# A change to a kernel

A Trainium2 kernel in raw Bass for eight cores. Each change is traced through the code before it is run; then its result is given, and at the end why.

## The inputs

From the reference program:

~~~python
kernel_name = 'mk_seq_postln_d1_jaxref_1024_578cf6'
def setup_inputs(seed: int = 0):
    np.random.seed(seed)
    _w = jnp.asarray
    def _L0_attn_setup():
        import jax, jax.numpy as jnp
        import numpy as np
        import math
        BATCH, L, D_IN, N_STATE, D_OUT = (16, 2048, 1024, 1024, 1024)
        INIT_SCALE = 0.5
        CLAMP = 1000000.0
        LN_EPS = 1e-05
        key = jax.random.key(seed)
        ku, ka, kb, kc = jax.random.split(key, 4)
        u = jax.random.normal(ku, (BATCH, L, D_IN), dtype=jnp.float32)
        A_diag = jax.random.normal(ka, (N_STATE,), dtype=jnp.float32) * 0.1
        Bmat = jax.random.normal(kb, (N_STATE, D_IN), dtype=jnp.float32) * (INIT_SCALE / math.sqrt(D_IN))
        Cmat = jax.random.normal(kc, (D_OUT, N_STATE), dtype=jnp.float32) * (INIT_SCALE / math.sqrt(D_IN))
        Dmat = jnp.zeros((D_OUT, D_IN), dtype=jnp.float32)
        h0 = jnp.zeros((N_STATE,), dtype=jnp.float32)
        ln_gamma = jnp.ones((D_OUT,), dtype=jnp.float32)
        ln_beta = jnp.zeros((D_OUT,), dtype=jnp.float32)
        return {'u': u, 'A_diag': A_diag, 'Bmat': Bmat, 'Cmat': Cmat, 'Dmat': Dmat, 'h0': h0, 'ln_gamma': ln_gamma, 'ln_beta': ln_beta}
    _L0_attn_in = _L0_attn_setup()
    def _L0_ffn_setup():
        import jax, jax.numpy as jnp
        import numpy as np
        B, T, H = (2, 2048, 1024)
        I = 4096
        HEADS = 4
        RET = 128
        NUM_EXPERTS = 4096
        NUM_KEYS = 64
        K = 8
        key = jax.random.key(seed)
        ks = jax.random.split(key, 7)
        return {'hidden_states': jax.random.normal(ks[0], (B, T, H), jnp.float32), 'W_up': jax.random.normal(ks[1], (I, H), jnp.float32) * 0.02, 'W_down': jax.random.normal(ks[2], (H, I), jnp.float32) * 0.02, 'W_q': jax.random.normal(ks[3], (HEADS * RET, H), jnp.float32) * 0.02, 'keys': jax.random.normal(ks[4], (HEADS, NUM_KEYS, 2, RET // 2), jnp.float32) * 0.02, 'down_embed': jax.random.normal(ks[5], (NUM_EXPERTS, H), jnp.float32) * 0.02, 'up_embed': jax.random.normal(ks[6], (NUM_EXPERTS, H), jnp.float32) * 0.02}
    _L0_ffn_in = _L0_ffn_setup()
    _d = {
        "L0_attn_u": _L0_attn_in["u"],
        "L0_attn_A_diag": _L0_attn_in["A_diag"],
        "L0_attn_Bmat": _L0_attn_in["Bmat"],
        "L0_attn_Cmat": _L0_attn_in["Cmat"],
        "L0_attn_Dmat": _L0_attn_in["Dmat"],
        "L0_attn_h0": _L0_attn_in["h0"],
        "L0_attn_ln_gamma": _L0_attn_in["ln_gamma"],
        "L0_attn_ln_beta": _L0_attn_in["ln_beta"],
        "L0_ffn_W_up": _L0_ffn_in["W_up"],
        "L0_ffn_W_down": _L0_ffn_in["W_down"],
        "L0_ffn_W_q": _L0_ffn_in["W_q"],
        "L0_ffn_keys": _L0_ffn_in["keys"],
        "L0_ffn_down_embed": _L0_ffn_in["down_embed"],
        "L0_ffn_up_embed": _L0_ffn_in["up_embed"],
    }
    _x0 = _d["L0_attn_u"]
    _d["L0_attn_u"] = jax.random.normal(jax.random.fold_in(jax.random.key(seed), 1), (4, 4096, 1024), dtype=_x0.dtype)
    del _x0
    return _d
~~~

## The kernel

This version passes the check below. Parts that the changes do not touch are left out, as marked.

~~~python
import numpy as np
from contextlib import ExitStack
import concourse.bass as bass
import concourse.mybir as mybir
from concourse.bass_utils import run_bass_kernel_spmd
F32 = mybir.dt.float32
BF16 = mybir.dt.bfloat16
U16 = mybir.dt.uint16
AF = mybir.ActivationFunctionType
ALU = mybir.AluOpType
AX = mybir.AxisListType
D = 1024
T = 2048
CH = 512
NCH = T // CH
NT = T // 128
KC = D // 128
E = 4096
HEADS = 4
NR = 4
NCY = NR * NCH
EPS = 1e-5
CLAMP = 1e6
XS = 60000.0
LN_XS = float(np.log(60000.0))
LN_TOP = float(np.log(65000.0))
def build_nc():
    nc = bass.Bass("TRN2", target_bir_lowering=False, dynamic_dma_scratch_size=16384)
    dt = lambda n, s, d_, k: nc.dram_tensor(n, s, d_, kind=k).ap()
    u_own = dt("u_own", [NCH, 128, KC * CH], F32, "ExternalInput")
    u_pre = dt("u_pre", [NCH, 128, KC * CH], F32, "ExternalInput")
    u_tok = dt("u_tok", [T, D], F32, "ExternalInput")
    selv = dt("selv", [128, 1], F32, "ExternalInput")
# ... lines 34 to 50 left out
    xy_h = dt("xy_h", [NT, 128, 1024], U16, "Internal")
    ctx = ExitStack()
    sb = lambda n, s, d_: ctx.enter_context(nc.sbuf_tensor(n, s, d_))
    sem = lambda n: ctx.enter_context(nc.semaphore(n))
    arena = sb("arena", [128, 205 * 512], BF16)
    def at(kb, cols, d_):
        size = 4 if d_ == F32 else 2
        lo = int(kb * 512)
        ap = arena[:, lo:lo + cols * size // 2]
        return ap if d_ == BF16 else ap.bitcast(d_)
    acc = [at(4 * i, D, F32) for i in range(NT)]
    wg, wu, wd, we = (at(64 + 16 * i, KC * D, BF16) for i in range(4))
    bmt_s, cmt_s, dmt_s = wu, wd, we
    wq_s = at(56, 4 * D, BF16)
    keys_s = at(52, 512, BF16)
    x1T = [at(128, 4 * D, BF16), at(154, 4 * D, BF16)]
    u_first = [at(8 * g, KC * CH, BF16) for g in range(NCH)]
    u_slot = [at(136, KC * CH, BF16), at(144, KC * CH, BF16), at(56, KC * CH, BF16)]
    uT = u_first + [u_slot[1], u_slot[0], u_slot[2], u_slot[1]]
    xs = [at(152 + 8 * i, KC * CH, BF16) for i in range(2)]
    gam, bet = at(168, D, F32), at(172, D, F32)
    utk = at(176, D, F32)
# ... lines 73 to 83 left out
    junk = at(203, D, BF16)
    xyo_x, xyo_y, xyo_t = xyo[:, 0:512], xyo[:, 512:768].bitcast(BF16), xyo[:, 768:1024]
    bn2 = [at(200 + i / 16, 12, F32) for i in range(2)]
    xy = [at(136 + 2 * i, 1024, U16) for i in range(3)]
    gbuf = [at(142 + 2 * i, 1024, BF16) for i in range(6)]
    mw = [at(162 + 8 * i, 4096, BF16) for i in range(2)]
    hs = at(178, KC * CH, BF16)
    stok = [at(203 - 2 * i, 1024, BF16) for i in range(2)]
    sT = [at(186 + 2 * i, 1024, BF16) for i in range(6)]
    junk2 = at(198, 1024, BF16)
    a_fm = sb("a_fm", [128, KC], F32)
    h0_fm = sb("h0_fm", [128, KC], F32)
    h02_fm = sb("h02_fm", [128, KC], F32)
    spa = sb("spa", [128, KC], F32)
    selv_sb = sb("selv_sb", [128, 1], F32)
    id_b = sb("id_b", [128, 128], BF16)
    mhalf = sb("mhalf", [128, 1], F32)
    init2 = sb("init2", [128, KC], F32)
    st = [sb("st%d" % i, [128, 16], F32) for i in range(2)]
    st2 = [sb("st2%d" % i, [128, 16], F32) for i in range(4)]
    ps = [ctx.enter_context(nc.psum_tensor("ps%d" % i, [128, 512], F32)) for i in range(7)]
    ptr = ctx.enter_context(nc.psum_tensor("ptr", [128, 1024], BF16))
    pre_bank = [ps[0], ps[1], ps[2], ps[3]]
    s_vec, s_gb, s_id, s_wq, s_keys = sem("s_vec"), sem("s_gb"), sem("s_id"), sem("s_wq"), sem("s_keys")
    s_bmt = [sem("s_bmt%d" % i) for i in range(4)]
    s_cmt, s_dmt = sem("s_cmt"), sem("s_dmt")
    s_uT = [sem("s_uT%d" % g) for g in range(2 * NCH)]
    s_utk, s_softplus = sem("s_utk"), sem("s_softplus")
    s_bu, s_scan, s_init2 = sem("s_bu"), sem("s_scan"), sem("s_init2")
    s_fold, s_wk = sem("s_fold"), sem("s_wk")
    s_y, s_gelu, s_sq, s_ln, s_x1b, s_x1 = (sem("s_y"), sem("s_gelu"), sem("s_sq"), sem("s_ln"),
                                            sem("s_x1b"), sem("s_x1"))
    s_tr, s_trev, s_sims, s_c1, s_ex, s_x2, s_c2 = (sem("s_tr"), sem("s_trev"), sem("s_sims"), sem("s_c1"),
                                                    sem("s_ex"), sem("s_x2"), sem("s_c2"))
    s_x1st = [sem("s_x1st0"), sem("s_x1st1")]
    s_xyst = sem("s_xyst")
    s_wg = [sem("s_wg0"), sem("s_wg1")]
    s_wu = [sem("s_wu0"), sem("s_wu1")]
    s_wd = [sem("s_wd0"), sem("s_wd1")]
    s_we = [sem("s_we0"), sem("s_we1")]
    s_x1T = [sem("s_x1T0"), sem("s_x1T1")]
    s_xy = [sem("s_xy%d" % i) for i in range(3)]
    s_g, s_gev, s_up, s_h, s_outp, s_acc = (sem("s_g"), sem("s_gev"), sem("s_up"), sem("s_h"),
                                            sem("s_outp"), sem("s_acc"))
    s_mask, s_arg, s_silu, s_pair, s_stok, s_str, s_sT = (sem("s_mask"), sem("s_arg"), sem("s_silu"), sem("s_pair"),
                                                          sem("s_stok"), sem("s_str"), sem("s_sT"))
    s_ln2, s_fin, s_out = sem("s_ln2"), sem("s_fin"), sem("s_out")
    s_mhalf, s_first, s_second, s_ls, s_root2, s_ls2, s_small2 = (
        sem("s_mhalf"), sem("s_first"), sem("s_second"), sem("s_ls"), sem("s_root2"), sem("s_ls2"), sem("s_small2"))
    half = lambda w, h: w[:, h * KC * 512:(h + 1) * KC * 512]
    blk = lambda g, n: g * KC + n + 1
    def next_blocks(i):
        return (2 * (i % 4), 2 * (i % 4) + 1) if i // 4 + 1 < NCH else ()
    y_bank = lambda i, h: ps[2 + (2 * i + h) % 3]
    sim_bank = lambda i: ps[{NT - 2: 4, NT - 1: 5}.get(i, 5 + i % 2)]
    def out_order(n):
        if n in (3, 7, 11):
            return [(t, h) for h in range(2) for t in range(4)]
        return [(t, h) for t in range(4) for h in range(2)]
    def out_after(q):
        n = q // 4
        return n * 8 + max(k for k, (t, h) in enumerate(out_order(n)) if t == q % 4) + 1
    block_ = nc.Block()
    block = block_.__enter__()
    def sync_all(sp):
        for dst, src in ((a_fm[:], afmv), (h0_fm[:], h0fm), (h02_fm[:], h0v2), (selv_sb[:], selv)):
# ... lines 150 to 153 left out
        for i in range(NT):
# ... lines 155 to 159 left out
            if i == 8:
                sp.wait_ge(s_x1st[0], 32)
                sp.wait_ge(s_x1st[1], 32)
                load_x1T(sp, 0)
            if i >= 5:
                store_xy(sp, i - 5)
            if i == 14:
                sp.wait_ge(s_y, 8)
                load_xy(sp, 0)
                load_xy(sp, 1)
                load_xy(sp, 2)
        sp.wait_ge(s_y, NT)
        load_x1T(sp, 1)
        for i in range(NT - 5, NT):
            if i >= NT - 3:
                store_x1t(sp, i)
            store_xy(sp, i)
        for n in range(NCY):
            if n + 1 < NCY:
                if n > 0:
                    sp.wait_ge(s_up, n * 8)
                    load_x1T(sp, n + 1)
            for t in range(4):
                q = 4 * n + t + 3
                if q < 4 * NCY:
                    sp.wait_ge(s_arg, q - 2)
                    load_xy(sp, q)
    def store_x1t(sp, i):
        sp.wait_ge(s_trev, i + 1)
        sp.dma_start(x1t_h[i], stage[i % 2]).then_inc(s_x1st[i % 2], 16)
    def store_xy(sp, i):
        sp.wait_ge(s_c2, 3 * (i + 1))
        sp.wait_ge(s_x2, i + 1)
        sp.dma_start(xy_h[i], xyo).then_inc(s_xyst, 16)
    def load_x1T(sp, n):
        c = n % NCH
        sp.dma_start(x1T[n % 2].rearrange("p (t c) -> p t c", t=4),
                     x1t_h[4 * c:4 * c + 4].rearrange("t p c -> p t c")).then_inc(s_x1T[n % 2], 16)
    def load_xy(sp, q):
        if q < NT:
            sp.wait_ge(s_xyst, 16 * (q + 1))
        sp.dma_start(xy[q % 3], xy_h[(q // 4 % NCH) * 4 + q % 4]).then_inc(s_xy[q % 3], 16)
    def load_uT(g, i):
        u = u_pre if i < NCH else u_own
        g.dma_start(uT[i], u[i % NCH]).then_inc(s_uT[i], 16)
    def load_bmt(g, j):
        g.dma_start(bmt_s[:, j * KC * 256:(j + 1) * KC * 256], bmt[j]).then_inc(s_bmt[j], 16)
    def load_half(g, dst, src, r, h, sems):
        g.dma_start(half(dst, h), src[2 * r + h]).then_inc(sems[h], 16)
    def pool_all(g):
        load_bmt(g, 0)
# ... lines 211 to 219 left out
        load_uT(g, NCH + 1)
        g.dma_start(id_b[:], identm).then_inc(s_id, 16)
        for h in range(2):
            load_half(g, wg, det, 0, h, s_wg)
# ... lines 224 to 226 left out
        for i in range(NT):
# ... lines 228 to 233 left out
            if i == 12:
                g.wait_ge(s_bu, blk(7, KC - 1))
                for h in range(2):
                    load_half(g, wu, wupt, 0, h, s_wu)
            if i + 1 < NT:
                pool_first(g, i + 1)
# ... lines 240 to 244 left out
        for r in range(1, NR):
# ... lines 246 to 250 left out
            for h in range(2):
                load_half(g, wu, wupt, r, h, s_wu)
            for h in range(2):
                g.wait_ge(s_outp, (n - 1) * 8 + 4 * (h + 1))
                load_half(g, wd, wdnt, r, h, s_wd)
                load_half(g, we, uem, r, h, s_we)
        for i in range(NT):
            if i < 12:
                pool_small2(g, i)
            else:
                s = st2[i % 4]
                g.wait_ge(s_ln2, 4 * (i - 12) + 3)
# ... lines 263 to 268 left out
    def store_out(g, i):
        g.wait_ge(s_fin, i + 1)
        g.dma_start(out_h[i * 128:(i + 1) * 128, :], acc[i]).then_inc(s_out, 16)
    def pool_first(g, i):
        b = 4 * i
        s = st[i % 2]
        g.wait_ge(s_sq, i + 1)
        g.tensor_scalar(s[:, 3:4], s[:, 0:1], s[:, 1:2], 1.0 / D, ALU.add, ALU.mult).then_inc(s_first, 1)
        g.wait_ge(s_first, b + 1)
        g.tensor_scalar(s[:, 4:5], s[:, 3:4], s[:, 3:4], s[:, 2:3], ALU.mult, ALU.subtract).then_inc(s_first, 1)
        g.wait_ge(s_first, b + 2)
        g.tensor_scalar(s[:, 4:5], s[:, 4:5], -1.0, EPS, ALU.mult, ALU.add).then_inc(s_first, 1)
        g.wait_ge(s_first, b + 3)
        g.tensor_tensor(s[:, 5:6], s[:, 4:5], mhalf[:], ALU.pow).then_inc(s_first, 1)
# ... lines 283 to 310 left out
    def pe_bu(t, g, n, bank):
        if n == 0:
            t.wait_ge(s_uT[g], 16)
        if g == 0 and n % 2 == 0:
            t.wait_ge(s_bmt[n // 2], 16)
        for kc in range(KC):
            m = t.matmul(bank[:], bmt_s[:, (n // 2) * KC * 256 + kc * 256 + (n % 2) * 128:][:, 0:128],
                         uT[g][:, kc * CH:(kc + 1) * CH], start=(kc == 0), stop=(kc == KC - 1))
        m.then_inc(s_bu, 1)
    def pe_own_bu(t, c, n):
        t.wait_ge(s_scan, blk(NCH + c, n) - 2)
        pe_bu(t, NCH + c, n, ps[n % 2])
    def pe_y_half(t, i, h):
        c = i // 4
        o = (i % 4) * 128
        bank = y_bank(i, h)
        if 2 * i + h >= 3:
            t.wait_ge(s_gelu, 2 * i + h - 2)
        if i == 0:
            t.wait_ge(s_dmt, 16)
        for kc in range(KC):
            t.matmul(bank[:], uT[NCH + c][:, kc * CH + o: kc * CH + o + 128],
                     dmt_s[:, kc * D + h * 512: kc * D + (h + 1) * 512], start=(kc == 0), stop=False)
        if i == 0:
            t.wait_ge(s_cmt, 16)
        if i % 4 == 0:
            t.wait_ge(s_scan, blk(NCH + c, KC - 1))
        for n in range(KC):
            m = t.matmul(bank[:], xs[c % 2][:, n * CH + o: n * CH + o + 128],
                         cmt_s[:, n * D + h * 512: n * D + (h + 1) * 512], start=False, stop=(n == KC - 1))
        if h == 1:
            m.then_inc(s_y, 1)
    def pe_fold(t):
        t.wait_ge(s_wq, 16)
        t.wait_ge(s_keys, 16)
        for kc in range(KC):
            bank = ps[6] if kc % 2 == 0 else ps[5]
            if kc >= 2:
                t.wait_ge(s_wk, kc - 1)
            for jb in range(8):
                m = t.matmul(bank[:, jb * 64:(jb + 1) * 64],
                             wq_s[:, (jb // 2) * D + kc * 128:(jb // 2) * D + (kc + 1) * 128],
                             keys_s[:, jb * 64:(jb + 1) * 64], start=True, stop=True)
            m.then_inc(s_fold, 1)
    def pe_tr(t, i):
        t.wait_ge(s_x1b, i + 1)
        if i == 0:
            t.wait_ge(s_id, 16)
        else:
            t.wait_ge(s_trev, i)
        for k in range(KC):
            m = t.transpose(ptr[:, k * 128:(k + 1) * 128], x1b[i % 2][:, k * 128:(k + 1) * 128], id_b[:])
        m.then_inc(s_tr, 1)
    def pe_sims(t, i):
        t.wait_ge(s_trev, i + 1)
        if i == 0:
            t.wait_ge(s_wk, KC)
        elif i == NT - 2:
            t.wait_ge(s_gelu, 2 * NT)
        elif i == NT - 1:
            t.wait_ge(s_c1, 6 * (NT - 3))
        elif i >= 2:
            t.wait_ge(s_c1, 6 * (i - 1))
        for kc in range(KC):
            m = t.matmul(sim_bank(i)[:], stage[i % 2][:, kc * 128:(kc + 1) * 128], wk[:, kc * 512:(kc + 1) * 512],
                         start=(kc == 0), stop=(kc == KC - 1))
        m.then_inc(s_sims, 1)
    def pe_g(t, n, tt):
        q = 4 * n + tt
        if tt == 0:
            t.wait_ge(s_x1T[n % 2], 16 * (n // 2 + 1))
        for h in range(2):
            if q == 0:
                t.wait_ge(s_scan, blk(7, KC - 1))
            else:
                t.wait_ge(s_gev, 2 * q + h - 1)
            if tt == 0 and n % NCH == 0:
                t.wait_ge(s_wg[h], 16 * (n // NCH + 1))
            for kc in range(KC):
                m = t.matmul(ps[h][:], x1T[n % 2][:, tt * D + kc * 128: tt * D + (kc + 1) * 128],
                             half(wg, h)[:, kc * 512:(kc + 1) * 512], start=(kc == 0), stop=(kc == KC - 1))
            m.then_inc(s_g, 1)
    def pe_up(t, n, i):
        if n % NCH == 0 and i % 4 == 0:
            t.wait_ge(s_wu[i // 4], 16 * (n // NCH + 1))
        if n > 0 or i >= 2:
            t.wait_ge(s_h, n * 8 + i - 1)
        else:
            t.wait_ge(s_gelu, 2 * (NT - 1) + i + 1)
        rhs = x1T[n % 2].rearrange("p (t k c) -> p k t c", t=4, k=KC)
        for kc in range(KC):
            m = t.matmul(ps[2 + i % 2][:], half(wu, i // 4)[:, kc * 512 + (i % 4) * 128: kc * 512 + (i % 4 + 1) * 128], rhs[:, kc],
                         start=(kc == 0), stop=(kc == KC - 1))
        m.then_inc(s_up, 1)
    def pe_out(t, n, k):
        tt, h = out_order(n)[k]
        idx = n * 8 + k
        bank = ps[4 + idx % 3]
        if k == 0:
            t.wait_ge(s_h, (n + 1) * 8)
        if n % NCH == 0:
            t.wait_ge(s_wd[h], 16 * (n // NCH + 1))
            t.wait_ge(s_we[h], 16 * (n // NCH + 1))
        if idx == 0:
            t.wait_ge(s_gelu, 2 * NT)
            t.wait_ge(s_c1, 6 * NT)
        elif idx >= 3:
            t.wait_ge(s_acc, idx - 2)
        for ic in range(KC):
            t.matmul(bank[:], hs[:, ic * CH + tt * 128: ic * CH + (tt + 1) * 128],
                     half(wd, h)[:, ic * 512:(ic + 1) * 512], start=(ic == 0), stop=False)
        t.wait_ge(s_sT, 4 * n + tt + 1)
        for ec in range(KC):
            m = t.matmul(bank[:], sT[(4 * n + tt) % 6][:, ec * 128:(ec + 1) * 128],
                         half(we, h)[:, ec * 512:(ec + 1) * 512], start=False, stop=(ec == KC - 1))
        m.then_inc(s_outp, 1)
    def pe_str(t, q):
        t.wait_ge(s_stok, q + 1)
        if q == 0:
            t.wait_ge(s_trev, NT)
        else:
            t.wait_ge(s_sT, q)
        for ec in range(KC):
            m = t.transpose(ptr[:, ec * 128:(ec + 1) * 128], stok[q % 2][:, ec * 128:(ec + 1) * 128], id_b[:])
        m.then_inc(s_str, 1)
    def tensor_all(t):
        for g in range(NCH):
            for n in range(KC):
                k = g * KC + n
                if k >= 4:
                    t.wait_ge(s_scan, k - 3)
                pe_bu(t, g, n, pre_bank[n % 4])
        for n in range(KC):
            if n == 0:
                t.wait_ge(s_scan, blk(NCH - 1, KC - 1))
            pe_own_bu(t, 0, n)
        for i in range(NT):
            blocks = next_blocks(i)
            pe_y_half(t, i, 0)
            if blocks:
                pe_own_bu(t, i // 4 + 1, blocks[0])
            pe_y_half(t, i, 1)
            if blocks:
                pe_own_bu(t, i // 4 + 1, blocks[1])
            if i == 0:
                pe_fold(t)
            if i >= 2:
                pe_tr(t, i - 2)
            if i >= 3:
                pe_sims(t, i - 3)
        pe_g(t, 0, 0)
        pe_tr(t, NT - 2)
        pe_sims(t, NT - 3)
        pe_g(t, 0, 1)
        pe_sims(t, NT - 2)
        pe_g(t, 0, 2)
        pe_g(t, 0, 3)
        pe_up(t, 0, 0)
        pe_tr(t, NT - 1)
        pe_up(t, 0, 1)
        pe_sims(t, NT - 1)
        pe_up(t, 0, 2)
        for i in range(3, 8):
            pe_up(t, 0, i)
        pe_g(t, 1, 0)
        pe_g(t, 1, 1)
        pe_str(t, 0)
        pe_out(t, 0, 0)
        pe_out(t, 0, 1)
        pe_g(t, 1, 2)
        pe_str(t, 1)
        pe_out(t, 0, 2)
        pe_out(t, 0, 3)
        pe_g(t, 1, 3)
        pe_str(t, 2)
        pe_out(t, 0, 4)
        pe_out(t, 0, 5)
        pe_str(t, 3)
        pe_out(t, 0, 6)
        pe_out(t, 0, 7)
        for i in range(8):
            pe_up(t, 1, i)
            if i == 5:
                pe_str(t, 4)
        pe_g(t, 2, 0)
        pe_str(t, 5)
        for tt in range(1, 4):
            pe_g(t, 2, tt)
        for k in range(8):
            pe_out(t, 1, k)
            if k == 1:
                pe_str(t, 6)
            if k == 4:
                pe_str(t, 7)
        pe_ups(t, 2)
        for n in range(3, NCY):
            pe_g(t, n, 0)
            pe_g(t, n, 1)
            pe_str(t, 4 * n - 2)
            pe_g(t, n, 2)
            pe_g(t, n, 3)
            for k in range(8):
                pe_out(t, n - 1, k)
                if k == 1:
                    pe_str(t, 4 * n - 1)
            pe_ups(t, n)
        pe_str(t, 4 * NCY - 2)
        for k in range(8):
            pe_out(t, NCY - 1, k)
            if k == 3:
                pe_str(t, 4 * NCY - 1)
    def pe_ups(t, n):
        for i in range(8):
            pe_up(t, n, i)
            if i == 1:
                pe_str(t, 4 * n)
            if i == 5:
                pe_str(t, 4 * n + 1)
    def act_gelu(sc, i):
        for h in range(2):
            if h == 0:
                sc.wait_ge(s_y, i + 1)
            sc.activation(acc[i][:, h * 512:(h + 1) * 512], y_bank(i, h)[:], AF.Gelu,
                          accum_out=st[i % 2][:, h:h + 1]).then_inc(s_gelu, 1)
        sc.wait_ge(s_gelu, 2 * i + 2)
        if i >= 2:
            sc.wait_ge(s_ls, 2 * (i - 1))
        sc.activation(junk, acc[i], AF.Square, scale=1.0 / 32.0,
                      accum_out=st[i % 2][:, 2:3]).then_inc(s_sq, 1)
    def act_norm(sc, i):
        sc.wait_ge(s_second, 5 * (i + 1))
        if i >= 2:
            sc.wait_ge(s_tr, i - 1)
        sc.activation(x1b[i % 2], acc[i], AF.Identity, bias=st[i % 2][:, 7:8], scale=st[i % 2][:, 6:7]).then_inc(s_x1b, 1)
        sc.activation(acc[i], acc[i], AF.Identity, bias=st[i % 2][:, 7:8], scale=st[i % 2][:, 6:7]).then_inc(s_x1, 1)
    def act_stat(sc, i):
        sc.wait_ge(s_ln, 4 * (i + 1))
        sc.wait_ge(s_sq, min(i + 2, NT))
        sc.activation(junk, acc[i], AF.Identity, accum_out=st[i % 2][:, 10:11]).then_inc(s_ls, 1)
        sc.wait_ge(s_ls, 2 * i + 1)
        sc.activation(junk, acc[i], AF.Square, scale=1.0 / 32.0, accum_out=st[i % 2][:, 11:12]).then_inc(s_ls, 1)
    def act_trev(sc, i):
        sc.wait_ge(s_tr, i + 1)
        if i >= 2:
            sc.wait_ge(s_x1st[i % 2], 16 * (i // 2))
            sc.wait_ge(s_sims, i - 1)
        sc.activation(stage[i % 2], ptr[:], AF.Copy).then_inc(s_trev, 1)
    def act_exp(sc, i):
        sc.wait_ge(s_c1, 6 * (i + 1))
        sc.activation(ex, ex, AF.Exp).then_inc(s_ex, 1)
        sc.wait_ge(s_ex, i + 1)
        if i > 0:
            sc.wait_ge(s_xyst, 16 * i)
        src = ex[:, 0:256].rearrange("p (h i) -> p i h", h=HEADS)
        sc.activation(xyo_x.rearrange("p (i h b) -> p i h b", h=HEADS, b=2),
                      src[:, :, :, None].to_broadcast([128, 64, HEADS, 2]), AF.Copy, scale=XS).then_inc(s_x2, 1)
    def act_gev(sc, n, tt):
        q = 4 * n + tt
        if q >= 6:
            sc.wait_ge(s_arg, q - 5)
        for h in range(2):
            sc.wait_ge(s_g, 2 * q + h + 1)
            sc.activation(gbuf[q % 6][:, h * 512:(h + 1) * 512], ps[h][:], AF.Copy).then_inc(s_gev, 1)
    def act_silu(sc, q):
        sc.wait_ge(s_arg, q + 1)
        sc.activation(mw[q % 2], mw[q % 2], AF.Silu, scale=1.0 / XS).then_inc(s_silu, 1)
    def act_h(sc, n, i):
        sc.wait_ge(s_up, n * 8 + i + 1)
        sc.activation(hs[:, i * CH:(i + 1) * CH], ps[2 + i % 2][:], AF.Silu).then_inc(s_h, 1)
    def act_sT(sc, q):
        sc.wait_ge(s_str, q + 1)
        if q >= 6:
            sc.wait_ge(s_outp, out_after(q - 6))
        elif q == 0:
            sc.wait_ge(s_x1st[0], 16 * 8)
            sc.wait_ge(s_x1st[1], 16 * 8)
        sc.activation(sT[q % 6], ptr[:], AF.Copy).then_inc(s_sT, 1)
    def act_stat2(sc, n, tt):
        i = 4 * (n % NCH) + tt
        s = st2[tt]
        sc.wait_ge(s_acc, n * 8 + 2 * tt + 2)
        if i > 0:
            sc.wait_ge(s_ls2, 2 * i)
        sc.activation(junk2, acc[i], AF.Identity, accum_out=s[:, 10:11]).then_inc(s_ls2, 1)
        sc.wait_ge(s_ls2, 2 * i + 1)
        sc.activation(junk2, acc[i], AF.Square, scale=1.0 / 32.0, accum_out=s[:, 11:12]).then_inc(s_ls2, 1)
    def act_fin(sc, i):
        s = st2[i % 4]
        if i < 12:
            sc.wait_ge(s_small2, 5 * (i + 1))
        else:
            sc.wait_ge(s_ln2, 4 * (i - 12 + 1))
        sc.activation(acc[i], acc[i], AF.Identity, bias=s[:, 7:8], scale=s[:, 6:7]).then_inc(s_fin, 1)
    def scalar_all(sc):
        sc.wait_ge(s_vec, 64)
        sc.activation(spa[:], a_fm[:], AF.Exp).then_inc(s_softplus, 1)
        sc.wait_ge(s_softplus, 2)
        sc.activation(spa[:], spa[:], AF.Ln).then_inc(s_softplus, 1)
        for i in range(NT):
            act_gelu(sc, i)
            if i == 0:
                for kc in range(KC):
                    sc.wait_ge(s_fold, kc + 1)
                    sc.activation(wk[:, kc * 512:(kc + 1) * 512], (ps[6] if kc % 2 == 0 else ps[5])[:],
                                  AF.Copy).then_inc(s_wk, 1)
            if i >= 1:
                act_stat(sc, i - 1)
# ... lines 618 to 625 left out
        act_trev(sc, NT - 2)
        act_gev(sc, 0, 1)
        act_exp(sc, NT - 4)
        act_norm(sc, NT - 1)
        act_gev(sc, 0, 2)
        act_exp(sc, NT - 3)
        act_gev(sc, 0, 3)
        act_trev(sc, NT - 1)
        sc.wait_ge(s_sims, NT)
        act_h(sc, 0, 0)
        act_h(sc, 0, 1)
        act_exp(sc, NT - 2)
        for i in range(2, 6):
            act_h(sc, 0, i)
        act_exp(sc, NT - 1)
        act_h(sc, 0, 6)
        act_h(sc, 0, 7)
        act_gev(sc, 1, 0)
        act_gev(sc, 1, 1)
        act_silu(sc, 0)
        act_sT(sc, 0)
        act_silu(sc, 1)
        act_gev(sc, 1, 2)
        act_sT(sc, 1)
        act_silu(sc, 2)
        act_gev(sc, 1, 3)
        act_sT(sc, 2)
        act_silu(sc, 3)
        act_sT(sc, 3)
        act_silu(sc, 4)
        for i in range(8):
            act_h(sc, 1, i)
            if i == 5:
                act_sT(sc, 4)
        act_silu(sc, 5)
        act_gev(sc, 2, 0)
        act_sT(sc, 5)
        act_gev(sc, 2, 1)
        act_gev(sc, 2, 2)
        act_silu(sc, 6)
        act_gev(sc, 2, 3)
        act_sT(sc, 6)
        act_silu(sc, 7)
        act_sT(sc, 7)
        act_silu(sc, 8)
        for i in range(8):
            act_h(sc, 2, i)
            if i == 1:
                act_sT(sc, 8)
            if i == 2:
                act_silu(sc, 9)
            if i == 5:
                act_sT(sc, 9)
        for n in range(3, NCY):
            act_cycle(sc, n)
        act_sT(sc, 4 * NCY - 2)
        act_fin(sc, NT - 6)
        act_sT(sc, 4 * NCY - 1)
        act_fin(sc, NT - 5)
        for tt in range(4):
            act_fin(sc, NT - 4 + tt)
    def act_cycle(sc, n):
        q = 4 * n
        done = 4 * ((n - 1) % NCH)
        last = n - 1 >= (NR - 1) * NCH
        act_gev(sc, n, 0)
        if n == 3:
            act_silu(sc, q - 2)
        act_gev(sc, n, 1)
        act_sT(sc, q - 2)
        act_gev(sc, n, 2)
        act_gev(sc, n, 3)
        if n == 3:
            act_silu(sc, q - 1)
        act_silu(sc, q)
        if last and done > 0:
            act_fin(sc, done - 2)
        act_sT(sc, q - 1)
        if last:
            act_stat2(sc, n - 1, 0)
        act_silu(sc, q + 1)
        if last and done > 0:
            act_fin(sc, done - 1)
        if last:
            act_stat2(sc, n - 1, 1)
            act_stat2(sc, n - 1, 2)
        if n > 3:
            act_silu(sc, q + 2)
        if last:
            act_fin(sc, done)
            act_stat2(sc, n - 1, 3)
        for i in range(8):
            act_h(sc, n, i)
            if i == 1:
                act_sT(sc, q)
            if i == 3 and n == 3:
                act_silu(sc, q + 2)
            if i == 5:
                act_sT(sc, q + 1)
                if last:
                    act_fin(sc, done + 1)
                if n > 3:
                    act_silu(sc, q + 3)
        if n == 3:
            act_silu(sc, q + 3)
    def dve_scan(v, g, n, bank):
        v.wait_ge(s_bu, blk(g, n))
        if g == 0:
            initial = h0_fm[:, n:n + 1]
        elif g == NCH:
            initial = init2[:, n:n + 1]
        else:
            initial = xs[(g - 1) % 2][:, (n + 1) * CH - 1:(n + 1) * CH]
            v.wait_ge(s_scan, blk(g - 1, n))
        v.tensor_tensor_scan(xs[g % 2][:, n * CH:(n + 1) * CH], a_fm[:, n:n + 1].to_broadcast([128, CH]), bank[:],
                             initial, ALU.mult, ALU.add).then_inc(s_scan, 1)
    def dve_own_scan(v, c, n):
        if n == 0 and c >= 2:
            v.wait_ge(s_y, 4 * (c - 1))
        dve_scan(v, NCH + c, n, ps[n % 2])
    def dve_norm(v, i):
        b = 4 * i
# ... lines 748 to 760 left out
    def dve_c1(v, i):
# ... lines 762 to 767 left out
        r8v = r8.rearrange("p (h a) -> p h a", h=HEADS)
        v.wait_ge(s_sims, i + 1)
        for jb in range(8):
            m = v.max(out=mx8[:, jb * 8:(jb + 1) * 8], in_=psim[:, jb * 64:(jb + 1) * 64])
# ... lines 772 to 808 left out
    def dve_select(v, n, tt):
        q = 4 * n + tt
        i0 = (n // NCH) * 16
        v.wait_ge(s_xy[q % 3], 16 * (q // 3 + 1))
        x2 = xy[q % 3][:, i0 * 8:(i0 + 16) * 8].rearrange("p (i h b) -> p i h b", h=HEADS, b=2)
        th = xy[q % 3][:, 768:1024].rearrange("p (h a b) -> p h a b", h=HEADS, b=2)
        m5 = mw[q % 2].rearrange("p (i h a b) -> p i h a b", h=HEADS, a=32, b=2)
        for h in range(HEADS):
            m = v.tensor_tensor(m5[:, :, h], x2[:, :, h][:, :, None, :].to_broadcast([128, 16, 32, 2]),
                                th[:, h][:, None].to_broadcast([128, 16, 32, 2]), ALU.is_ge)
        m.then_inc(s_mask, 1)
    def dve_first(v, n, tt):
        q = 4 * n + tt
        i0 = (n // NCH) * 16
        x2 = xy[q % 3][:, i0 * 8:(i0 + 16) * 8].rearrange("p (k b) -> p k b", b=2)
        m4 = mw[q % 2].rearrange("p (k a b) -> p k a b", a=32, b=2)
        v.wait_ge(s_mask, 3 * q + 1)
        v.tensor_tensor(m4, m4, x2[:, :, None, :].to_broadcast([128, 64, 32, 2]), ALU.mult).then_inc(s_mask, 1)
    def dve_second(v, n, tt):
        q = 4 * n + tt
        y = xy[q % 3][:, 512:768].bitcast(BF16)
        m3 = mw[q % 2].rearrange("p (i k) -> p i k", k=256)
        v.wait_ge(s_mask, 3 * q + 2)
        v.tensor_tensor(m3, m3, y[:, None, :].to_broadcast([128, 16, 256]), ALU.mult).then_inc(s_mask, 1)
    def dve_arg(v, n, tt):
        q = 4 * n + tt
        g3 = gbuf[q % 6].rearrange("p (i j) -> p i j", j=64)
        m4 = mw[q % 2].rearrange("p (i h j) -> p i h j", h=HEADS, j=64)
        v.wait_ge(s_gev, 2 * q + 2)
        v.wait_ge(s_mask, 3 * q + 3)
        v.tensor_tensor(m4, m4, g3[:, :, None, :].to_broadcast([128, 16, HEADS, 64]), ALU.mult).then_inc(s_arg, 1)
    def dve_sum(v, q):
        m3 = mw[q % 2].rearrange("p (i k) -> p i k", k=256)
        v.wait_ge(s_silu, q + 1)
        v.tensor_tensor(m3[:, :, 0:128], m3[:, :, 0:128], m3[:, :, 128:256], ALU.add).then_inc(s_pair, 1)
        if q >= 2:
            v.wait_ge(s_str, q - 1)
        elif q == 1:
            v.wait_ge(s_xyst, 16 * NT)
        else:
            v.wait_ge(s_ls, 2 * NT)
        v.wait_ge(s_pair, q + 1)
        v.tensor_tensor(stok[q % 2].rearrange("p (i j) -> p i j", j=64), m3[:, :, 0:64], m3[:, :, 64:128],
                        ALU.add).then_inc(s_stok, 1)
    def dve_acc(v, n, k):
        tt, h = out_order(n)[k]
        idx = n * 8 + k
        a = acc[4 * (n % NCH) + tt][:, h * 512:(h + 1) * 512]
        v.wait_ge(s_outp, idx + 1)
        if n < NCH:
            v.wait_ge(s_x1, NT)
        else:
            v.wait_ge(s_acc, (n - NCH + 1) * 8)
        v.tensor_tensor(a, a, ps[4 + idx % 3][:], ALU.add).then_inc(s_acc, 1)
        if n == NCY - 1 and h == 1:
            dve_stats2(v, n, tt)
    def dve_stats2(v, n, tt):
# ... lines 866 to 878 left out
    def vector_all(v):
# ... lines 880 to 887 left out
        v.wait_ge(s_scan, blk(NCH - 1, KC - 1))
        last = xs[(NCH - 1) % 2].rearrange("p (n c) -> p n c", n=KC)[:, :, CH - 1]
        v.scalar_tensor_tensor(init2[:], last, selv_sb[:, 0:1], h02_fm[:], ALU.mult, ALU.add).then_inc(s_init2, 1)
        v.wait_ge(s_init2, 1)
# ... lines 892 to 919 left out
        dve_gates(v, 2, 3, None, ())
        for n in range(3, NCY):
            first = 0 if n == 3 else 1
            for tt in range(4):
                k = 4 * (tt - first)
                dve_gates(v, n, tt, n - 1, range(k, k + 4) if 0 <= k < 8 else ())
        dve_sum(v, 4 * NCY - 1)
        for k in range(8):
            dve_acc(v, NCY - 1, k)
    def dve_gates(v, n, tt, n_out, ks):
        q = 4 * n + tt
# ... lines 931 to 941 left out
        if ks:
            dve_acc(v, n_out, ks[0] if late else ks[2])
        dve_arg(v, n, tt)
        if ks:
            dve_acc(v, n_out, ks[1] if late else ks[3])
    block.sync(sync_all)
    block.gpsimd(pool_all)
# ... lines 949 to 951 left out
    block_.__exit__(None, None, None)
    return nc, ctx
def shard_inputs(inputs):
    f32 = lambda x: np.ascontiguousarray(np.asarray(x, dtype=np.float32))
    u = f32(inputs["L0_attn_u"])
    Bm = f32(inputs["L0_attn_Bmat"])
    Cm = f32(inputs["L0_attn_Cmat"])
    Dm = f32(inputs["L0_attn_Dmat"])
    A = f32(inputs["L0_attn_A_diag"])
# ... lines 961 to 968 left out
    ue = f32(inputs["L0_ffn_up_embed"])
    fm = lambda v: np.ascontiguousarray(v.reshape(KC, 128).T)
    kp = np.zeros((128, 512), np.float32)
    for p in range(2):
# ... lines 973 to 976 left out
    def by_parts(w, cols):
        k = w.shape[0] // 128
        return np.ascontiguousarray(w.reshape(k, 128, -1, cols).transpose(2, 1, 0, 3).reshape(-1, 128, k * cols))
    def by_ranges(w):
        return np.concatenate([by_parts(w[r * 1024:(r + 1) * 1024], 512) for r in range(NR)])
# ... lines 982 to 989 left out
    }
    zeros_u = np.zeros((NCH, 128, KC * CH), np.float32)
    zkc = np.zeros((128, KC), np.float32)
    in_maps = []
    for c in range(8):
        b, half = c // 2, c % 2
        m = dict(shared)
        m["u_tok"] = np.ascontiguousarray(u[b, half * T:(half + 1) * T])
        m["u_own"] = by_parts(m["u_tok"].T, CH)
        m["u_pre"] = by_parts(u[b, :T].T, CH) if half else zeros_u
        m["selv"] = np.full((128, 1), float(half), np.float32)
        m["h0v2"] = zkc if half else fm(h0)
        in_maps.append(m)
    return in_maps
def kernel(**inputs):
    in_maps = shard_inputs(inputs)
    nc, ctx = build_nc()
    ctx.close()
    res = run_bass_kernel_spmd(nc, in_maps, core_ids=list(range(8)))
    out = np.zeros((4, 4096, D), np.float32)
    for c in range(8):
        b, half = c // 2, c % 2
        out[b, half * T:(half + 1) * T] = np.asarray(res.results[c]["out"])
    return out
~~~

## The check

Each version is built for the chip and then run in the instruction-level simulator with its race detector on. The run must end, and the outputs must be finite and agree with the reference within bounds. A version can fail by a data race, a semaphore race, a deadlock, NaN or inf, wrong values, a read of memory that it has not written, or a refusal by the build. The simulator fills memory that was never written with NaN and refuses most reads of bytes that still belong to an earlier tile. The race detector takes semaphore waits and drains, with what follows from them, as order. Queue order serves between TensorE's matmuls and transposes, except in the row-tile case below; on another engine it does not order a compute instruction's write after an earlier compute instruction's read, whatever the distance. It also counts as data races, when nothing orders them, two engines on one PSUM bank and 32-partition quadrant, reads included; two matmuls from different row tiles of one tiling mode into one bank and quadrant; and two Pool instructions in which different Q7 cores both read or both write the same 16 partitions, the cores being counted from each operand's start partition. A wait on an engine's compute instruction covers its earlier compute instructions. Most reads of SBUF or PSUM bytes last written under another tensor's name are refused, padding included.

## Change 1, to the kernel above

~~~diff
--- before.py
+++ after.py
@@ -101,8 +101,9 @@
     init2 = sb("init2", [128, KC], F32)
     st = [sb("st%d" % i, [128, 16], F32) for i in range(2)]
     st2 = [sb("st2%d" % i, [128, 16], F32) for i in range(4)]
-    ps = [ctx.enter_context(nc.psum_tensor("ps%d" % i, [128, 512], F32)) for i in range(7)]
-    ptr = ctx.enter_context(nc.psum_tensor("ptr", [128, 1024], BF16))
+    ps = [ctx.enter_context(nc.psum_tensor("ps%d" % i, [128, 512], F32)) for i in range(8)]
+    ptr = ps[7][:].bitcast(BF16)
+    up_bank = lambda idx: ps[(2, 3, 7)[idx % 3]]
     pre_bank = [ps[0], ps[1], ps[2], ps[3]]
     s_vec, s_gb, s_id, s_wq, s_keys = sem("s_vec"), sem("s_gb"), sem("s_id"), sem("s_wq"), sem("s_keys")
     s_bmt = [sem("s_bmt%d" % i) for i in range(4)]
@@ -125,8 +126,9 @@
     s_xy = [sem("s_xy%d" % i) for i in range(3)]
     s_g, s_gev, s_up, s_h, s_outp, s_acc = (sem("s_g"), sem("s_gev"), sem("s_up"), sem("s_h"),
                                             sem("s_outp"), sem("s_acc"))
-    s_mask, s_arg, s_silu, s_pair, s_stok, s_str, s_sT = (sem("s_mask"), sem("s_arg"), sem("s_silu"), sem("s_pair"),
-                                                          sem("s_stok"), sem("s_str"), sem("s_sT"))
+    s_mask, s_arg, s_silu, s_pair, s_stok = (sem("s_mask"), sem("s_arg"), sem("s_silu"), sem("s_pair"),
+                                                  sem("s_stok"))
+    s_sT = [sem("s_sT%d" % i) for i in range(6)]
     s_ln2, s_fin, s_out = sem("s_ln2"), sem("s_fin"), sem("s_out")
     s_mhalf, s_first, s_second, s_ls, s_root2, s_ls2, s_small2 = (
         sem("s_mhalf"), sem("s_first"), sem("s_second"), sem("s_ls"), sem("s_root2"), sem("s_ls2"), sem("s_small2"))
@@ -180,13 +182,25 @@
                     sp.wait_ge(s_up, n * 8)
                     load_x1T(sp, n + 1)
             for t in range(4):
-                q = 4 * n + t + 3
-                if q < 4 * NCY:
-                    sp.wait_ge(s_arg, q - 2)
-                    load_xy(sp, q)
+                q = 4 * n + t
+                if q > 0:
+                    transpose_gates(sp, q - 1)
+                if q + 3 < 4 * NCY:
+                    sp.wait_ge(s_arg, q + 1)
+                    load_xy(sp, q + 3)
+        transpose_gates(sp, 4 * NCY - 1)
     def store_x1t(sp, i):
         sp.wait_ge(s_trev, i + 1)
         sp.dma_start(x1t_h[i], stage[i % 2]).then_inc(s_x1st[i % 2], 16)
+    def transpose_gates(sp, q):
+        sp.wait_ge(s_stok, q + 1)
+        if q >= 6:
+            sp.wait_ge(s_outp, out_after(q - 6))
+        elif q == 0:
+            sp.wait_ge(s_x1st[0], 16 * 8)
+            sp.wait_ge(s_x1st[1], 16 * 8)
+            sp.wait_ge(s_sims, NT)
+        sp.dma_start_transpose(sT[q % 6].rearrange("p (k c) -> p k c", k=KC), stok[q % 2]).then_inc(s_sT[q % 6], 16)
     def store_xy(sp, i):
         sp.wait_ge(s_c2, 3 * (i + 1))
         sp.wait_ge(s_x2, i + 1)
@@ -393,13 +407,16 @@
     def pe_up(t, n, i):
         if n % NCH == 0 and i % 4 == 0:
             t.wait_ge(s_wu[i // 4], 16 * (n // NCH + 1))
-        if n > 0 or i >= 2:
-            t.wait_ge(s_h, n * 8 + i - 1)
+        idx = n * 8 + i
+        if idx >= 3:
+            t.wait_ge(s_h, idx - 2)
+        elif idx < 2:
+            t.wait_ge(s_gelu, 2 * (NT - 1) + i + 1)
         else:
-            t.wait_ge(s_gelu, 2 * (NT - 1) + i + 1)
+            t.wait_ge(s_trev, NT)
         rhs = x1T[n % 2].rearrange("p (t k c) -> p k t c", t=4, k=KC)
         for kc in range(KC):
-            m = t.matmul(ps[2 + i % 2][:], half(wu, i // 4)[:, kc * 512 + (i % 4) * 128: kc * 512 + (i % 4 + 1) * 128], rhs[:, kc],
+            m = t.matmul(up_bank(idx)[:], half(wu, i // 4)[:, kc * 512 + (i % 4) * 128: kc * 512 + (i % 4 + 1) * 128], rhs[:, kc],
                          start=(kc == 0), stop=(kc == KC - 1))
         m.then_inc(s_up, 1)
     def pe_out(t, n, k):
@@ -419,20 +436,11 @@
         for ic in range(KC):
             t.matmul(bank[:], hs[:, ic * CH + tt * 128: ic * CH + (tt + 1) * 128],
                      half(wd, h)[:, ic * 512:(ic + 1) * 512], start=(ic == 0), stop=False)
-        t.wait_ge(s_sT, 4 * n + tt + 1)
+        t.wait_ge(s_sT[(4 * n + tt) % 6], 16 * ((4 * n + tt) // 6 + 1))
         for ec in range(KC):
             m = t.matmul(bank[:], sT[(4 * n + tt) % 6][:, ec * 128:(ec + 1) * 128],
                          half(we, h)[:, ec * 512:(ec + 1) * 512], start=False, stop=(ec == KC - 1))
         m.then_inc(s_outp, 1)
-    def pe_str(t, q):
-        t.wait_ge(s_stok, q + 1)
-        if q == 0:
-            t.wait_ge(s_trev, NT)
-        else:
-            t.wait_ge(s_sT, q)
-        for ec in range(KC):
-            m = t.transpose(ptr[:, ec * 128:(ec + 1) * 128], stok[q % 2][:, ec * 128:(ec + 1) * 128], id_b[:])
-        m.then_inc(s_str, 1)
     def tensor_all(t):
         for g in range(NCH):
             for n in range(KC):
@@ -474,58 +482,22 @@
             pe_up(t, 0, i)
         pe_g(t, 1, 0)
         pe_g(t, 1, 1)
-        pe_str(t, 0)
-        pe_out(t, 0, 0)
-        pe_out(t, 0, 1)
-        pe_g(t, 1, 2)
-        pe_str(t, 1)
-        pe_out(t, 0, 2)
-        pe_out(t, 0, 3)
-        pe_g(t, 1, 3)
-        pe_str(t, 2)
-        pe_out(t, 0, 4)
-        pe_out(t, 0, 5)
-        pe_str(t, 3)
-        pe_out(t, 0, 6)
-        pe_out(t, 0, 7)
+        for tt in range(4):
+            if tt < 2:
+                pe_g(t, 1, 2 + tt)
+            pe_out(t, 0, 2 * tt)
+            pe_out(t, 0, 2 * tt + 1)
         for i in range(8):
             pe_up(t, 1, i)
-            if i == 5:
-                pe_str(t, 4)
-        pe_g(t, 2, 0)
-        pe_str(t, 5)
-        for tt in range(1, 4):
-            pe_g(t, 2, tt)
-        for k in range(8):
-            pe_out(t, 1, k)
-            if k == 1:
-                pe_str(t, 6)
-            if k == 4:
-                pe_str(t, 7)
-        pe_ups(t, 2)
-        for n in range(3, NCY):
-            pe_g(t, n, 0)
-            pe_g(t, n, 1)
-            pe_str(t, 4 * n - 2)
-            pe_g(t, n, 2)
-            pe_g(t, n, 3)
+        for n in range(2, NCY):
+            for tt in range(4):
+                pe_g(t, n, tt)
             for k in range(8):
                 pe_out(t, n - 1, k)
-                if k == 1:
-                    pe_str(t, 4 * n - 1)
-            pe_ups(t, n)
-        pe_str(t, 4 * NCY - 2)
+            for i in range(8):
+                pe_up(t, n, i)
         for k in range(8):
             pe_out(t, NCY - 1, k)
-            if k == 3:
-                pe_str(t, 4 * NCY - 1)
-    def pe_ups(t, n):
-        for i in range(8):
-            pe_up(t, n, i)
-            if i == 1:
-                pe_str(t, 4 * n)
-            if i == 5:
-                pe_str(t, 4 * n + 1)
     def act_gelu(sc, i):
         for h in range(2):
             if h == 0:
@@ -576,15 +548,7 @@
         sc.activation(mw[q % 2], mw[q % 2], AF.Silu, scale=1.0 / XS).then_inc(s_silu, 1)
     def act_h(sc, n, i):
         sc.wait_ge(s_up, n * 8 + i + 1)
-        sc.activation(hs[:, i * CH:(i + 1) * CH], ps[2 + i % 2][:], AF.Silu).then_inc(s_h, 1)
-    def act_sT(sc, q):
-        sc.wait_ge(s_str, q + 1)
-        if q >= 6:
-            sc.wait_ge(s_outp, out_after(q - 6))
-        elif q == 0:
-            sc.wait_ge(s_x1st[0], 16 * 8)
-            sc.wait_ge(s_x1st[1], 16 * 8)
-        sc.activation(sT[q % 6], ptr[:], AF.Copy).then_inc(s_sT, 1)
+        sc.activation(hs[:, i * CH:(i + 1) * CH], up_bank(n * 8 + i)[:], AF.Silu).then_inc(s_h, 1)
     def act_stat2(sc, n, tt):
         i = 4 * (n % NCH) + tt
         s = st2[tt]
@@ -643,44 +607,29 @@
         act_gev(sc, 1, 0)
         act_gev(sc, 1, 1)
         act_silu(sc, 0)
-        act_sT(sc, 0)
         act_silu(sc, 1)
         act_gev(sc, 1, 2)
-        act_sT(sc, 1)
         act_silu(sc, 2)
         act_gev(sc, 1, 3)
-        act_sT(sc, 2)
         act_silu(sc, 3)
-        act_sT(sc, 3)
         act_silu(sc, 4)
         for i in range(8):
             act_h(sc, 1, i)
-            if i == 5:
-                act_sT(sc, 4)
         act_silu(sc, 5)
         act_gev(sc, 2, 0)
-        act_sT(sc, 5)
         act_gev(sc, 2, 1)
         act_gev(sc, 2, 2)
         act_silu(sc, 6)
         act_gev(sc, 2, 3)
-        act_sT(sc, 6)
         act_silu(sc, 7)
-        act_sT(sc, 7)
         act_silu(sc, 8)
         for i in range(8):
             act_h(sc, 2, i)
-            if i == 1:
-                act_sT(sc, 8)
             if i == 2:
                 act_silu(sc, 9)
-            if i == 5:
-                act_sT(sc, 9)
         for n in range(3, NCY):
             act_cycle(sc, n)
-        act_sT(sc, 4 * NCY - 2)
         act_fin(sc, NT - 6)
-        act_sT(sc, 4 * NCY - 1)
         act_fin(sc, NT - 5)
         for tt in range(4):
             act_fin(sc, NT - 4 + tt)
@@ -692,7 +641,6 @@
         if n == 3:
             act_silu(sc, q - 2)
         act_gev(sc, n, 1)
-        act_sT(sc, q - 2)
         act_gev(sc, n, 2)
         act_gev(sc, n, 3)
         if n == 3:
@@ -700,7 +648,6 @@
         act_silu(sc, q)
         if last and done > 0:
             act_fin(sc, done - 2)
-        act_sT(sc, q - 1)
         if last:
             act_stat2(sc, n - 1, 0)
         act_silu(sc, q + 1)
@@ -716,12 +663,8 @@
             act_stat2(sc, n - 1, 3)
         for i in range(8):
             act_h(sc, n, i)
-            if i == 1:
-                act_sT(sc, q)
             if i == 3 and n == 3:
                 act_silu(sc, q + 2)
-            if i == 5:
-                act_sT(sc, q + 1)
                 if last:
                     act_fin(sc, done + 1)
                 if n > 3:
@@ -842,7 +785,7 @@
         v.wait_ge(s_silu, q + 1)
         v.tensor_tensor(m3[:, :, 0:128], m3[:, :, 0:128], m3[:, :, 128:256], ALU.add).then_inc(s_pair, 1)
         if q >= 2:
-            v.wait_ge(s_str, q - 1)
+            v.wait_ge(s_sT[(q - 2) % 6], 16 * ((q - 2) // 6 + 1))
         elif q == 1:
             v.wait_ge(s_xyst, 16 * NT)
         else:
~~~

### Trace

1. The hunks in order.
- PSUM: `ps` grows to 8 tensors, `ptr = ps[7][:].bitcast(BF16)`, and `up_bank` rotates banks 2, 3, 7.
- Semaphores: `s_str` goes; `s_sT` becomes six.
- `sync_all`: `transpose_gates(sp, q - 1)` enters the tail loop, with one more call after it. The new function reads `stok[q % 2]` and writes `sT[q % 6]`.
- `pe_up`: new waits and bank. `pe_out`: waits on `s_sT[...]`. `pe_str` and its calls go; the loops of `tensor_all` are rewritten.
- `act_h`: new bank. `act_sT` and its calls go, including two inside the last loop of `act_cycle`.
- `dve_sum`: waits on `s_sT` in place of `s_str`.

2. PSUM space. Seven fp32 tensors of 2 KiB and one bf16 `ptr` of 2 KiB become eight of 2 KiB, which is 8 banks of 2 KiB per partition, the whole of PSUM. `ptr` is now a view under the name `ps7`, so the bytes that `pe_tr` writes and `act_trev` reads keep one tensor name. Space closes.

3. Up banks. idx 0 takes ps[2], 1 takes ps[3], 2 takes ps[7], 3 takes ps[2] again.
- idx 0 waits `s_gelu` 31. `y_bank(15, 0)` is ps[2 + 30 % 3] = ps[2], read by gelu number 31.
- idx 1 waits 32, and `y_bank(15, 1)` is ps[3], read by gelu number 32.
- idx 2 waits `s_trev` 16, the last read of `ptr`; `pe_tr(t, NT - 1)` stands before `pe_up(t, 0, 1)`.
- idx 3 waits `s_h` 1, the read of idx 0. idx 127, the last, waits `s_h` 125, the read of idx 124, and 127 % 3 = 124 % 3 = 1.
No bank is reused before its reader ends, and no gate transpose uses ps[7] any more.

4. Is the DMA transpose legal? Source and destination are bf16 in SBUF with 128 partitions, and it is issued from SP. The Trainium skill's DMA page asks for a 2-byte dtype, an SBUF destination, a partition count that is a multiple of 16, and HWDGE; all hold. `sT` starts at KiB offsets from 186, so 32-byte alignment holds. The view `p (k c)` with k = 8 gives element [p, k, c] from source row c, column k * 128 + p, the layout that eight 128×128 transposes gave. All transposes sit on one stream, SP. How the builder treats this call is not shown, so a small risk remains.

5. Order of `stok` and `sT`.
- Transpose q waits `s_stok` q + 1. `dve_sum(q)` for q ≥ 2 waits `s_sT[(q - 2) % 6]` at 16 * ((q - 2) // 6 + 1): for q = 8, slot 0 at 32, which transposes 0 and 6 together reach. The full count means that the read of `stok[0]` is over.
- Transpose 6 rewrites slot 0 after `s_outp` ≥ `out_after(0)` = 0 * 8 + 1 + 1 = 2, both readers of tile 0. For q = 18, `out_after(12)`: `out_order(3)` has h outermost, tile 0 at k = 0 and 4, so 24 + 5 = 29.
- Can two transposes in flight share one semaphore? Transpose 6 is issued only after out 2, which waited for slot 0 at 16. So no.
- Transpose 0 waits both `s_x1st` at 128 and `s_sims` 16. `s_stok` 1 follows `act_silu(0)`, which stands after every `act_exp`. What lines 73 to 83 place under KiB 186 to 198 is left out.

6. Does the SP queue block itself? At n, SP waits `s_up` 8n, loads x1T(n + 1), then issues transpose 4n - 1. PE order is g(n), out(n - 1), up(n). out(n - 1) tile 3 needs transpose 4n - 1, which needs only up(n - 1), earlier in PE order. Trip n = 2: transpose 7 follows `s_up` 16, finished before g(2). `load_xy(q + 3)` waits `s_arg` q + 1 after transpose q - 1, which needs the sum of q - 1; DVE does that sum without needing xy(q + 3). At n = 4, t = 3, transpose 18 waits out 29, on PE after g(4); out 28 (k = 4) waits `s_acc` 26, from `dve_acc(3, 1)`, in the k range 0 to 3 given to gate 17. No cycle is seen here.

7. The removed calls in ACT. Before, in the last loop of `act_cycle`, `if i == 5:` held `act_sT(sc, q + 1)`, `if last: act_fin(sc, done + 1)` and `if n > 3: act_silu(sc, q + 3)`. The diff removes the `if i == 5:` line and the `act_sT` line, but leaves the other two statements at their old indentation. What owns them now? The line above is `if i == 3 and n == 3:` with the body `act_silu(sc, q + 2)`, at the same depth as the remaining `if last:` and `if n > 3:`. So both become part of the n == 3 body. It parses.

8. Run that body. At n = 3: `last` is n - 1 = 2 ≥ 12, false; `n > 3` is false. For n ≥ 4 the outer condition fails. So neither statement ever runs: `act_silu(sc, q + 3)` is never issued for n = 4 to 15, nor `act_fin(sc, done + 1)` for the last cycles.

9. Count `s_silu`. Cycles 0 to 2 issue 0 to 9. n = 3, q = 12: 10, 11, 12, 13, then 14 at i == 3, and 15 by `if n == 3: act_silu(sc, q + 3)` after the loop. Total 16. n = 4 issues 16, 17, 18, so 19. Each of the 12 cycles 4 to 15 adds 3: 16 + 36 = 52 over the whole run. The printed end of `vector_all` is `dve_sum(v, 4 * NCY - 1)`, q = 63, with `v.wait_ge(s_silu, q + 1)`, which asks for 64. No other printed line increments `s_silu`. That wait can never be met.

10. Where does it stop first? `dve_sum(19)` waits `s_silu` 20. The count stands at 19 until `act_silu(20)`, which waits `s_arg` 21, that is `dve_arg` of gate 20. `dve_gates` is partly left out, but its printed tail after `dve_arg` holds only one `dve_acc`, and one sum alone follows the final gate, so sum q - 1 stands before arg q in this steady part. DVE then waits in gate 20 for ACT while ACT waits in cycle 5 for DVE. Even if the hidden lines differ, the total of 52 against 64 settles the matter.

11. Remaining count: `s_fin` also falls short. `act_fin(done + 1)` is lost for n = 13, 14, 15, with done 0, 4 and 8, so tiles 1, 5 and 9 have no `act_fin` among the printed calls, and `store_out` for later tiles would wait too. The stall of step 10 comes earlier.

12. Weighing. The new banks, slots, transpose order and SP waits hold on the printed lines; the builder's treatment of the transpose call is the only risk met before execution. The lost `act_silu(sc, q + 3)` is certain on every schedule and stops DVE and ACT around gate 20, before any wrong output can be stored. The forecast is a deadlock.

Verdict before the run: it deadlocks (chance of passing: 2 in 100).

### Result

The version deadlocked.

~~~text
DeadlockException: Deadlock detected!
simulate(): machine quiescent with 5 timeline(s) still parked — deadlock:
  Core 0: DVE waits for ACT, ACT waits for DVE.
  Core 0: DVE is stuck at I-9774 (EventSemaphore, just before kernel.py:786): s_silu (Sem163) is 19 and must be >= 20. ACT I-7935 (Activation, kernel.py:548) would add 1, but comes 1 instruction after I-7934, where ACT is stuck; 32 more instructions would add to it.
  Core 0: ACT is stuck at I-7934 (EventSemaphore, just before kernel.py:548): s_arg (Sem162) is 20 and must be >= 21. DVE I-9783 (TensorTensor, kernel.py:782) would add 1, but comes 9 instructions after I-9774, where DVE is stuck; 43 more instructions would add to it.
  Core 0: PE is stuck at I-4049 (EventSemaphore, just before kernel.py:437): s_acc (Sem160) is 32 and must be >= 33. DVE I-9791 (TensorTensor, kernel.py:805) would add 1, but comes 17 instructions after I-9774, where DVE is stuck; 95 more instructions would add to it.
  Core 0: SP is stuck at I-293 (EventSemaphore, just before kernel.py:203): s_stok (Sem165) is 19 and must be >= 20. DVE I-9778 (TensorTensor, kernel.py:794) would add 1, but comes 4 instructions after I-9774, where DVE is stuck; 44 more instructions would add to it.
  Core 0: PL is stuck at I-861 (EventSemaphore, just before kernel.py:222): s_g (Sem155) is 48 and must be >= 64. PE I-4228 (Matmult, kernel.py:404) would add 1, but comes 179 instructions after I-4049, where PE is stuck; 79 more instructions would add to it.
~~~

## Trying a fix

Steps 7 to 10 already found this fault. The message ties to them exactly: DVE's wait for `s_silu` 20 with 19 present is the sum of gate 19, and ACT's wait for `s_arg` 21 with 20 present is `act_silu(20)`. The lost guard `if i == 5:` must return.

~~~diff
--- before.py
+++ after.py
@@ -666,4 +666,5 @@
             if i == 3 and n == 3:
                 act_silu(sc, q + 2)
+            if i == 5:
                 if last:
                     act_fin(sc, done + 1)
~~~

The guard gives each of cycles 4 to 15 its fourth `act_silu`, so the total is 52 + 12 = 64, and tiles 1, 5 and 9 regain `act_fin`. No space or semaphore changes. The SP waits trace without a cycle through the last gate. What the deadlock may have hidden is the element order of the DMA transpose, or a race around `stok` and `sT`; both look right on the printed lines. Chance of passing: 84 in 100.

The patched version passed the check.

The pass confirms the restored guard, and with it that the DMA transpose's element order and the waits on `stok` and `sT` satisfy the simulator; the patched version was not run on a chip. The patch cures the fault: the missing calls are issued again, at their old place in the cycle. It adds no wait beyond those of the restored calls and gives up no part of the change. The try's statement that the SP waits trace without a cycle rests partly on the left-out lines of `dve_gates`; the pass settles it, not the printed lines alone. No other printed deletion leaves statements under a wrong condition.

## Why change 1 failed

The rule comes from the code: a wait needs enough increments issued by instructions that do not themselves stand behind that wait. Before the change, `if i == 5:` protected these lines by giving both surviving statements their own condition. A chip would hang too (not run): the Trainium skill's page on debugging hangs names unsatisfiable semaphore waits as a cause.

The trace in hindsight. Steps 7 to 10 decided it, and the message confirms both stuck waits.

Step 6 is too narrow where it says transpose 4n - 1 "needs only up(n - 1)". The lines of `transpose_gates` also wait `s_stok` 4n and, for q ≥ 6, `s_outp` at `out_after(q - 6)`. The conclusion about the new SP order still stands, since the patched version passes.

Step 10 inferred the order of sum 19 before arg 20 without seeing the left-out lines of `dve_gates`; the message bears it out. Step 4's doubt about the builder is settled: the version was built and simulated.

To carry over. When calls are deleted from a shared `if` body, check which condition the surviving statements fall under, then count every semaphore those statements increment against each of its waits, leaving out the increments that stand behind that wait.
